# A change to a kernel

A Trainium2 kernel in Tile. Each change is traced through the code before it is run; then its result is given, and at the end why.

## The inputs

From the reference program:

~~~python
kernel_name = 'mk_conv_seq_d2_conv_nhwc128_c3e75e'
~~~

The reference program's inputs, by name, type and shape:

~~~text
x: float32 [8, 128, 128, 128]
L0_conv_w_qkv: float32 [128, 384]
L0_conv_w_out: float32 [128, 128]
L0_conv_b_out: float32 [128]
L0_conv_gamma: float32 [128]
L0_conv_beta: float32 [128]
L1_conv_Win: float32 [128, 512]
L1_conv_conv_w: float32 [256, 1, 3, 3]
L1_conv_conv_b: float32 [256]
L1_conv_Wxproj: float32 [256, 10]
L1_conv_dt_weight: float32 [4, 256, 8]
L1_conv_A_log: float32 [1024, 1]
L1_conv_D_param: float32 [1024]
L1_conv_dt_bias: float32 [1024]
L1_conv_gamma: float32 [256]
L1_conv_beta: float32 [256]
L1_conv_Wout: float32 [256, 128]
~~~

## The kernel

This version passes the check below.

~~~python
from contextlib import ExitStack, contextmanager
import concourse.bass as bass
import concourse.tile as tile
from concourse import mybir
from concourse.masks import make_identity
from concourse._compat import with_exitstack
F32 = mybir.dt.float32
BF16 = mybir.dt.bfloat16
AF = mybir.ActivationFunctionType
ALU = mybir.AluOpType
AX = mybir.AxisListType
PSUM = bass.MemoryType.PSUM
DRAM = bass.MemoryType.DRAM
P = 128
B = 8
H = W = 128
L = H * W
NH, HD = 4, 32
NC2 = 2
R = 8
K = 4
GW = 4
GN = GW * H
NG = W // GW
BK = 4
LATER = 1
CH = 1024
CW = CH // H
NCH = L // CH
EPS0 = 1e-3
EPS1 = 1e-5
NAT, TURN = 0, 1
def split3(nc, parts, x):
    for j in range(3):
        nc.vector.tensor_copy(parts[j], x)
        if j < 2:
            nc.vector.tensor_tensor(x, x, parts[j], ALU.subtract)
def pipeline(n, stages):
    for t in range(n + max(lag for lag, _ in stages)):
        for lag, stage in stages:
            if 0 <= t - lag < n:
                stage(t - lag)
def deepest_first(*stages):
    return [(i, s) for i, s in reversed(list(enumerate(stages)))]
@contextmanager
def in_order(tc):
    bb = tc.nc.cur_bb
    first = len(bb.bb.instructions)
    yield
    assert tc.nc.cur_bb is bb
    info = mybir.DependencyInfo(mybir.DependencyClass.NoSync, mybir.DependencyReason.DATA)
    last = {}
    for i in bb.bb.instructions[first:]:
        if i.engine in last:
            tc.add_manual_dep(i, last[i.engine].name, info, reason="in_order")
        last[i.engine] = i
@with_exitstack
def layer0(ctx: ExitStack, tc, xT, w_qkv, w_out, b_out, gamma, beta, win, x1, zs):
    nc = tc.nc
    const = ctx.enter_context(tc.tile_pool(name="l0c", bufs=1))
    wp = ctx.enter_context(tc.tile_pool(name="l0w", bufs=2))
    sm = ctx.enter_context(tc.tile_pool(name="l0s", bufs=4))
    ps = ctx.enter_context(tc.tile_pool(name="l0p", bufs=6, space=PSUM))
    psc = ctx.enter_context(tc.tile_pool(name="l0pc", bufs=1, space=PSUM))
    ident = const.tile([P, P], F32, name="ident")
    make_identity(nc, ident)
    ones = const.tile([P, P], F32, name="ones")
    nc.vector.memset(ones, 1.0)
    half = const.tile([P, GW], F32, name="half")
    nc.vector.memset(half, -0.5)
    wq = const.tile([P, 3 * P], F32, name="wq")
    nc.sync.dma_start(wq, w_qkv)
    wz = const.tile([P, NC2 * P], F32, name="wz")
    nc.sync.dma_start(wz, win[:, NC2 * P :])
    wo = const.tile([P, P], F32, name="wo")
    nc.sync.dma_start(wo, w_out)
    bb = const.tile([P, GW, P], F32, name="bb")
    for i in range(GW):
        nc.sync.dma_start(bb[:, i, :], b_out.to_broadcast([P, P]))
    gb = const.tile([P, 2], F32, name="gb")
    nc.sync.dma_start(gb[:, 0:1], gamma)
    nc.sync.dma_start(gb[:, 1:2], beta)
    mean = const.tile([P, 2], F32, name="mean")
    nc.vector.tensor_reduce(mean[:, 0:1], wo, AX.X, ALU.add)
    nc.vector.tensor_reduce(mean[:, 1:2], bb[:, 0, :], AX.X, ALU.add)
    nc.vector.tensor_scalar(mean, mean, 1.0 / P, None, ALU.mult)
    nc.vector.tensor_scalar(wo, wo, mean[:, 0:1], None, ALU.subtract)
    nc.vector.tensor_scalar(bb, bb, mean[:, 1:2], None, ALU.subtract)
    xs = [const.tile([P, W, H], F32, name=f"x{i}") for i in range(2)]
    vts, ctxs = [], []
    for i in range(3):
        vt = const.tile([P, GW, P + 1], F32, name=f"vt{i}")
        nc.vector.memset(vt[:, :, P : P + 1], 1.0)
        vts.append(vt)
    for i in range(2):
        cn = const.tile([P, P], F32, name=f"ctxn{i}")
        nc.vector.memset(cn, 0.0)
        ctxs.append(cn)
    total = const.tile([P, P + 1], F32, name="total")
    pc = psc.tile([P, P + 1], F32, name="pc")
    pm = psc.tile([P, 2, P], F32, name="pmx")
    def group(b, g):
        return xs[b % 2][:, g * GW : (g + 1) * GW, :]
    def load(b, pieces=range(8)):
        for i in pieces:
            s = slice(16 * i, 16 * i + 16)
            nc.sync.dma_start(xs[b % 2][:, s, :], xT[b, :, s, :])
    def gate(b):
        turned = b % K >= 2
        more = b + 2 < B
        for g in range(NG):
            v = group(b, g)
            if turned:
                v = wp.tile([P, GW, P], F32, name="v", tag="o", bufs=3)
                nc.vector.tensor_copy(
                    v, xs[b % 2].rearrange("p w h -> p h w")[:, g * GW : (g + 1) * GW, :]
                )
            for c in range(NC2):
                pz = ps.tile([P, GW, P], F32, name="pz", tag="ps")
                nc.tensor.matmul(pz, wz[:, c * P : c * P + P], v, start=True, stop=True)
                z = wp.tile([P, GW, P], F32, name="z", tag="k", bufs=7)
                nc.scalar.activation(z, pz, AF.Silu)
                nc.sync.dma_start(zs[b, c][:, g * GN : g * GN + GN], z.rearrange("p w h -> p (w h)"))
            if more and not turned and g % 4 == 3:
                load(b + 2, [g // 4])
        if more and turned:
            load(b + 2)
    def context(b):
        ks, pks, ms, runs, scales = {}, {}, {}, {}, {}
        def key(g):
            pk = ps.tile([P, GW, P], F32, name="pk", tag="ps")
            nc.tensor.matmul(pk, wq[:, P : 2 * P], group(b, g), start=True, stop=True)
            ks[g] = k = wp.tile([P, GW, P], F32, name="k", tag="k", bufs=7)
            nc.scalar.copy(k, pk)
            pks[g] = pk
        def larger(g):
            pk = pks.pop(g)
            j, i = divmod(g, BK)
            if i == 1:
                runs[j] = run = wp.tile([P, GW, P], F32, name="run")
                nc.vector.tensor_tensor(run, pk, ks[g - 1], ALU.max)
            elif i > 1:
                nc.vector.tensor_tensor(runs[j], pk, runs[j], ALU.max)
            if i == BK - 1:
                run = runs[j]
                nc.vector.tensor_tensor(run[:, 0:2], run[:, 0:2], run[:, 2:4], ALU.max)
                nc.vector.tensor_tensor(run[:, 0], run[:, 0], run[:, 1], ALU.max)
        def fold(g):
            j, i = divmod(g, BK)
            if i < BK - 1:
                return
            run = runs.pop(j)
            turned = ps.tile([P, P], F32, name="pmt", tag="ps")
            nc.tensor.transpose(turned, run[:, 0, :], ident)
            ms[j] = m = sm.tile([P, 1], F32, name="m")
            nc.vector.tensor_reduce(m, turned, AX.X, ALU.max)
            if j:
                nc.vector.tensor_tensor(m, m, ms[j - 1], ALU.max)
                scales[j] = a = sm.tile([P, 1], F32, name="a")
                nc.vector.tensor_tensor(a, ms.pop(j - 1), m, ALU.subtract)
            runs[j] = dg = sm.tile([P, P], F32, name="dg", bufs=2)
            nc.vector.tensor_scalar(dg, ident, m, None, ALU.mult)
        def spread(g):
            j, i = divmod(g, BK)
            if i == BK - 1:
                nc.tensor.matmul(pm[:, j % 2, :], ones, runs.pop(j), start=True, stop=True)
                if j:
                    nc.scalar.activation(scales[j], scales[j], AF.Exp)
        def value(g):
            pv = ps.tile([P, GW, P], F32, name="pv", tag="ps")
            nc.tensor.matmul(pv, wq[:, 2 * P : 3 * P], group(b, g), start=True, stop=True)
            nc.scalar.copy(vts[g % 3][:, :, 0:P], pv)
        def subtract(g):
            mb = pm[:, g // BK % 2 : g // BK % 2 + 1, :]
            nc.vector.tensor_tensor(ks[g], ks[g], mb.to_broadcast([P, GW, P]), ALU.subtract)
        def raise_to(g):
            nc.scalar.activation(ks[g], ks[g], AF.Exp)
        def add(g):
            k = ks.pop(g)
            j, n = divmod(g, BK)
            for i in range(GW):
                nc.tensor.matmul(
                    pc, k[:, i, :], vts[g % 3][:, i, :],
                    start=(n == 0 and i == 0), stop=(n == BK - 1 and i == GW - 1),
                )
            if n < BK - 1:
                return
            if j:
                nc.vector.scalar_tensor_tensor(total, total, scales.pop(j), pc, ALU.mult, ALU.add)
            else:
                nc.vector.tensor_copy(total, pc)
            if g == NG - 1:
                rs = sm.tile([P, 1], F32, name="rs")
                nc.vector.reciprocal(rs, total[:, P : P + 1])
                for h in range(NH):
                    s = slice(HD * h, HD * h + HD)
                    nc.vector.tensor_scalar(
                        ctxs[b % 2][s, s], total[s, s], rs[s, :], HD**-0.5, ALU.mult, ALU.mult
                    )
        return key, larger, fold, spread, value, subtract, raise_to, add
    def attend(b):
        cn = ctxs[b % 2]
        qs, gs, os, vs, ys = {}, {}, {}, {}, {}
        def query(g):
            pq = ps.tile([P, GW * NH, HD], F32, name="pq", tag="ps")
            nc.tensor.matmul(pq, wq[:, 0:P], group(b, g), start=True, stop=True)
            qm = sm.tile([P, GW * NH, 1], F32, name="qm")
            nc.vector.tensor_reduce(qm, pq, AX.X, ALU.max)
            qs[g] = q = wp.tile([P, GW * NH, HD], F32, name="q", bufs=3)
            nc.vector.tensor_tensor(q, pq, qm.to_broadcast([P, GW * NH, HD]), ALU.subtract)
        def exponent(g):
            nc.scalar.activation(qs[g], qs[g], AF.Exp)
        def normalize(g):
            q = qs[g]
            t = sm.tile([P, GW * NH, 1], F32, name="qs")
            nc.vector.tensor_reduce(t, q, AX.X, ALU.add)
            nc.vector.reciprocal(t, t)
            nc.gpsimd.tensor_tensor(q, q, t.to_broadcast([P, GW * NH, HD]), ALU.mult)
        def through_wo(g):
            q = qs.pop(g).rearrange("p (w n) d -> p w (n d)", w=GW)
            pg = ps.tile([P, GW, P], F32, name="pg", tag="ps")
            for i in range(GW):
                nc.tensor.matmul(pg[:, i, :], q[:, i, :], wo, start=True, stop=True)
            gs[g] = gt = wp.tile([P, GW, P], F32, name="gt")
            nc.scalar.copy(gt, pg)
        def through_context(g):
            po = ps.tile([P, GW, P], F32, name="po", tag="ps")
            nc.tensor.matmul(po, cn, gs.pop(g), start=True, stop=True)
            os[g] = o = wp.tile([P, GW, P], F32, name="o", bufs=3)
            nc.vector.tensor_tensor(o, po, bb, ALU.add)
            vs[g] = sq = wp.tile([P, GW, P], F32, name="sq")
            nc.scalar.activation(sq, o, AF.Square)
        def variance(g):
            var = sm.tile([P, GW], F32, name="var")
            nc.vector.tensor_reduce(var, vs[g], AX.X, ALU.add)
            vs[g] = var
        def scale(g):
            var = vs[g]
            nc.gpsimd.tensor_scalar(var, var, 1.0 / P, EPS0, ALU.mult, ALU.add)
            rstd = sm.tile([P, GW, 1], F32, name="rstd")
            nc.gpsimd.tensor_tensor(rstd[:, :, 0], var, half, ALU.pow)
            vs[g] = d = wp.tile([P, GW, P], F32, name="d")
            i3 = ident.rearrange("p (o c) -> p o c", o=1)
            nc.gpsimd.tensor_tensor(
                d, i3.to_broadcast([P, GW, P]), rstd.to_broadcast([P, GW, P]), ALU.mult
            )
        def turn(g):
            o, d = os.pop(g), vs.pop(g)
            ys[g] = pt = ps.tile([P, GW, P], F32, name="pt", tag="ps")
            for i in range(GW):
                nc.tensor.matmul(pt[:, i, :], o[:, i, :], d[:, i, :], start=True, stop=True)
        def finish(g):
            y = wp.tile([P, GW, P], F32, name="x1t")
            nc.scalar.activation(y, ys.pop(g), AF.Identity, bias=gb[:, 1:2], scale=gb[:, 0:1])
            xg = group(b, g)
            nc.gpsimd.tensor_tensor(xg, y, xg, ALU.add)
            if g % 2 == 1:
                t = xs[b % 2][:, (g - 1) * GW : (g + 1) * GW, :].rearrange("p w h -> p (w h)")
                nc.sync.dma_start(x1[b][:, (g - 1) * GN : (g + 1) * GN], t)
        return query, exponent, normalize, through_wo, through_context, variance, scale, turn, finish
    def image(b):
        key = larger = fold = spread = value = subtract = raise_to = add = None
        query = exponent = normalize = through_wo = through_context = None
        variance = scale = turn = finish = None
        later = LATER if b >= 0 else 0
        if b + 1 < B:
            key, larger, fold, spread, value, subtract, raise_to, add = context(b + 1)
        if b >= 0:
            (query, exponent, normalize, through_wo, through_context, variance, scale, turn,
             finish) = attend(b)
        def at(stage, g):
            if stage is not None and 0 <= g < NG:
                stage(g)
        for t in range(later + NG + BK + 2):
            a = t - later
            at(scale, t - 2)
            at(finish, t - 3)
            at(query, t)
            at(through_wo, t - 1)
            at(exponent, t)
            at(subtract, a - BK - 1)
            at(raise_to, a - BK - 1)
            at(key, a)
            at(normalize, t)
            at(fold, a - 1)
            at(value, a - BK - 1)
            at(larger, a)
            at(through_context, t - 1)
            at(add, a - BK - 2)
            at(turn, t - 2)
            at(spread, a - 1)
            at(variance, t - 1)
            if t == 0 and b > 0:
                gate(b - 1)
    with in_order(tc):
        load(0)
        load(1)
        for b in range(-1, B):
            image(b)
        gate(B - 1)
@with_exitstack
def layer1_front(ctx: ExitStack, tc, x1, win, conv_w, conv_b, wxp, d_par, ubs, xds, xps, gts, gs):
    nc = tc.nc
    const = ctx.enter_context(tc.tile_pool(name="l1c", bufs=1))
    big = ctx.enter_context(tc.tile_pool(name="l1b", bufs=1))
    wp = ctx.enter_context(tc.tile_pool(name="l1w", bufs=3))
    pa = ctx.enter_context(tc.tile_pool(name="l1pa", bufs=2, space=PSUM))
    pj = ctx.enter_context(tc.tile_pool(name="l1pj", bufs=1, space=PSUM))
    pm = ctx.enter_context(tc.tile_pool(name="l1pm", bufs=2, space=PSUM))
    ON_PE = ((1, -1), (1, 1))
    ON_ACT = ((-1, -1), (-1, 0), (-1, 1))
    ON_DVE = ((0, -1), (0, 0), (0, 1), (1, 0))
    def tap(dw, dh):
        return 3 * (dh + 1) + dw + 1
    ident = const.tile([P, P], F32, name="ident1")
    make_identity(nc, ident)
    one3 = const.tile([3, P], BF16, name="one3")
    nc.vector.memset(one3, 1.0)
    cw = const.tile([P, NC2, 9], F32, name="cw")
    nc.sync.dma_start(cw, conv_w.rearrange("(c p) t -> p c t", p=P))
    cb = const.tile([P, NC2], F32, name="cb")
    nc.sync.dma_start(cb, conv_b.rearrange("(c p) o -> p (c o)", p=P))
    wx = const.tile([P, NC2, 32], F32, name="wx")
    nc.vector.memset(wx, 0.0)
    nc.sync.dma_start(wx[:, :, 0 : R + 2], wxp.rearrange("(c p) r -> p c r", p=P))
    bsel = const.tile([P, 2, P], F32, name="bsel")
    for hf in range(2):
        nc.vector.tensor_copy(bsel[:, hf, :], ident[:, 32 * hf + R : 32 * hf + R + 1].to_broadcast([P, P]))
    sd = const.tile([P, K, NC2], F32, name="sd")
    nc.sync.dma_start(sd, d_par.rearrange("(k c p) o -> p k (c o)", p=P, c=NC2))
    wi = const.tile([P, NC2, P], F32, name="wi")
    nc.sync.dma_start(wi, win[:, 0 : NC2 * P].rearrange("p (c m) -> p c m", c=NC2))
    wt = const.tile([P, len(ON_PE), NC2, P], F32, name="wt")
    ones = wp.tile([P, P], F32, name="ones1", tag="tb", bufs=4)
    nc.vector.memset(ones, 1.0)
    for j, d in enumerate(ON_PE):
        for c in range(NC2):
            dg = wp.tile([P, P], F32, name="dg1", tag="tb", bufs=4)
            nc.vector.tensor_scalar(dg, ident, cw[:, c, tap(*d) : tap(*d) + 1], None, ALU.mult)
            p = pm.tile([P, P], F32, name="pw", tag="m")
            nc.tensor.matmul(p, ones, dg, start=True, stop=True)
            nc.vector.tensor_tensor(wt[:, j, c, :], wi[:, c, :], p, ALU.mult)
    xins, xbs, xdt = [], [], []
    for i in range(2):
        xi = const.tile([P, CW + 1, H + 2], F32, name=f"xi{i}")
        nc.gpsimd.memset(xi, 0.0)
        xins.append(xi)
        xb = const.tile([P, NC2, CW + 2, H + 2], F32, name=f"xb{i}")
        nc.gpsimd.memset(xb, 0.0)
        xbs.append(xb)
        xd = const.tile([P, 512], F32, name=f"xd{i}")
        nc.gpsimd.memset(xd, 0.0)
        xdt.append(xd)
    ures = big.tile([P, NC2, L], F32, name="ures")
    uturn = ures.rearrange("p c (w h) -> p c h w", h=H)
    inner = slice(1, H + 1)
    N = B * NCH
    SEQ = (4, 6, 5, 7, 0, 1, 2, 3)
    def place_of(n):
        return SEQ[n // NCH % B], n % NCH
    accs, sums, pxs, prs, pbs, gls, dus = {}, {}, {}, {}, {}, {}, {}
    def load(n):
        b, g = place_of(n)
        x = xins[n % 2]
        cols = CW + 1 if g < NCH - 1 else CW
        src = x1[b].rearrange("c (w h) -> c w h", h=H)[:, g * CW : g * CW + cols, :]
        nc.sync.dma_start(x[:, 0:cols, inner], src)
        if g == NCH - 1:
            nc.gpsimd.memset(x[:, CW, :], 0.0)
    def project(n, c):
        pxs[n, c] = px = pj.tile([P, CW, H], F32, name="pxb", tag="pj")
        for hf in range(2):
            nc.tensor.matmul(
                px[:, hf * 4 : hf * 4 + 4, :], wi[:, c, :], xins[n % 2][:, hf * 4 : hf * 4 + 4, inner],
                start=True, stop=True,
            )
    def place(n, c):
        g = n % NCH
        xb, old = xbs[n % 2], xbs[(n - 1) % 2]
        nc.scalar.copy(xb[:, c, 1 : CW + 1, inner], pxs.pop((n, c)))
        if g == 0:
            nc.gpsimd.memset(xb[:, c, 0, :], 0.0)
        else:
            nc.scalar.copy(old[:, c, CW + 1, inner], xb[:, c, 1, inner])
            nc.scalar.copy(xb[:, c, 0, inner], old[:, c, CW, inner])
        if g == NCH - 1:
            nc.gpsimd.memset(xb[:, c, CW + 1, :], 0.0)
    def at(n, c, dw, dh):
        return xbs[n % 2][:, c, 1 + dw : 1 + dw + CW, 1 + dh : 1 + dh + H]
    def taps_pe(n, c):
        accs[n, c] = acc = pa.tile([P, CW, H], F32, name="acc", tag="acc")
        for hf in range(2):
            s = slice(hf * 4, hf * 4 + 4)
            for j, (dw, dh) in enumerate(ON_PE):
                x = xins[n % 2][:, hf * 4 + dw : hf * 4 + dw + 4, 1 + dh : 1 + dh + H]
                nc.tensor.matmul(acc[:, s, :], wt[:, j, c, :], x, start=(j == 0), stop=(j == len(ON_PE) - 1))
    def taps_act(n, c):
        for j, d in enumerate(ON_ACT):
            if j:
                t = wp.tile([P, CW, H], F32, name="tap", tag="tb", bufs=4)
            else:
                t = wp.tile([P, CW, H], F32, name="tap", tag="ta", bufs=2)
            nc.scalar.activation(t, at(n, c, *d), AF.Copy, scale=cw[:, c, tap(*d) : tap(*d) + 1])
            if j:
                nc.gpsimd.tensor_tensor(sums[n, c], sums[n, c], t, ALU.add)
            else:
                sums[n, c] = t
    def taps_dve(n, c):
        acc = accs[n, c]
        nc.vector.tensor_tensor(acc, sums.pop((n, c)), acc, ALU.add)
        for d in ON_DVE:
            nc.vector.scalar_tensor_tensor(
                acc, at(n, c, *d), cw[:, c, tap(*d) : tap(*d) + 1], acc, ALU.mult, ALU.add
            )
    def silu(n, c):
        g = n % NCH
        u = ures[:, c, g * CH : g * CH + CH]
        nc.scalar.activation(u, accs.pop((n, c)).rearrange("p w h -> p (w h)"), AF.Silu, bias=cb[:, c : c + 1])
    def rows(n):
        g = n % NCH
        prs[n] = p = pm.tile([2 * 32, 512], F32, name="pr", tag="m")
        for c in range(NC2):
            for hf in range(2):
                u = ures[:, c, g * CH + hf * 512 : g * CH + hf * 512 + 512]
                nc.tensor.matmul(p[32 * hf : 32 * hf + 32, :], wx[:, c, :], u, start=(c == 0), stop=(c == NC2 - 1))
    def keep_rows(n):
        b, g = place_of(n)
        t = xdt[n % 2]
        nc.scalar.copy(t[0:64, :], prs.pop(n))
        for hf in range(2):
            s = slice(g * CH + hf * 512, g * CH + hf * 512 + 512)
            nc.sync.dma_start(xds[b][:, s], t[32 * hf : 32 * hf + R + 2, :])
    def spread(n, hf):
        pbs[n, hf] = p = pm.tile([P, 1, 512], F32, name="pb", tag="m")
        nc.tensor.matmul(p[:, 0, :], bsel[:, hf, :], xdt[n % 2], start=True, stop=True)
    def by_b(n):
        b, g = place_of(n)
        dst = ubs[b, NAT].rearrange("c p l -> p c l")
        for hf in range(2):
            s = slice(g * CH + hf * 512, g * CH + hf * 512 + 512)
            u = ures[:, :, s]
            nc.vector.tensor_tensor(u, u, pbs.pop((n, hf)).to_broadcast([P, NC2, 512]), ALU.mult)
            nc.sync.dma_start(dst[:, :, s], u)
    def sums_at(n, c):
        b, g = place_of(n)
        i = NCH - 1 - g if b // 2 % 2 == 1 else g
        if b >= 4:
            return gts[b % 2, c, :, i].rearrange("p e q -> p (e q)")
        return gs[b % 2, c][:, i * CH : i * CH + CH]
    def load_sum(n, c):
        b, g = place_of(n)
        if b // 2 != 2:
            gls[n, c] = gl = wp.tile([P, CH], F32, name="gl", tag="d", bufs=2)
            if b // 2 == 0:
                nc.sync.dma_start(gl.rearrange("p (e q) -> p e q", e=NCH), gts[b % 2, c, :, :, g])
            else:
                nc.sync.dma_start(gl, sums_at(n, c))
    def sum_d(n):
        b, g = place_of(n)
        s = b // 2
        for c in range(NC2):
            t = wp.tile([P, CH], F32, name="du", tag="tb", bufs=4)
            u, dst = ures[:, c, g * CH : g * CH + CH], t
            if s >= 2:
                u = u.rearrange("p (w i h) -> p w i h", w=CW, h=8)
                dst = t.rearrange("p (i w h) -> p w i h", w=CW, h=8)
            nc.scalar.activation(dst, u, AF.Copy, scale=sd[:, s, c : c + 1])
            if s == 0:
                gl = gls.pop((n, c)).rearrange("p (e h) -> p h e", h=8)
                tw = t.rearrange("p (w h) -> p w h", w=CW)
                nc.gpsimd.tensor_tensor(tw, tw, gl, ALU.add)
            elif s != 2:
                gl = gls.pop((n, c))
                nc.gpsimd.tensor_tensor(gl, gl, t[:, ::-1] if s % 2 == 1 else t, ALU.add)
                t = gl
            dus[n, c] = t
    def store_sum(n, c):
        nc.sync.dma_start(sums_at(n, c), dus.pop((n, c)))
    half = (R + 2) // 2
    xws = {}
    def load_rows(b, i):
        r = slice(i * half, i * half + half)
        xws[b, i] = x = wp.tile([P, half, H], F32, name="xw", tag="tc", bufs=2)
        nc.sync.dma_start(x, xds[b].rearrange("r (w h) -> w r h", h=H)[:, r, :])
    def split(b, i):
        r = slice(i * half, i * half + half)
        x = xws.pop((b, i))
        pt = pj.tile([P, half, P], F32, name="ptx", tag="pj")
        for j in range(half):
            nc.tensor.transpose(pt[:, j, :], x[:, j, :], ident)
        y = wp.tile([P, half, W], F32, name="xh", tag="tc", bufs=2)
        nc.scalar.copy(y, pt)
        for order, v in ((TURN, y), (NAT, x)):
            q = wp.tile([P, 3, half, P], BF16, name="parts", tag="tb", bufs=4)
            split3(nc, [q[:, j] for j in range(3)], v)
            dst = xps[b, order].rearrange("j r (a e) -> a j r e", e=P)
            for j in range(3):
                nc.sync.dma_start(dst[:, j, r, :], q[:, j])
    def turn(dst):
        for c in range(NC2):
            for i in range(NCH):
                k = NCH * c + i
                t = wp.tile([P, CW, W], F32, name="turned", tag="tc" if k % 3 == 2 else "tb", bufs=2 if k % 3 == 2 else 4)
                copy = nc.scalar.copy if k % 5 in (1, 3) else nc.vector.tensor_copy
                copy(t, uturn[:, c, i * CW : i * CW + CW, :])
                nc.sync.dma_start(dst[c][:, i * CH : i * CH + CH], t.rearrange("p h w -> p (h w)"))
    def step(n):
        live, then, later, before = 0 <= n < N, 0 <= n + 1 < N, 0 <= n + 2 < N, 1 <= n <= N
        b, g = place_of(n)
        if live:
            taps_dve(n, 0)
        if before:
            keep_rows(n - 1)
        if then:
            project(n + 1, 1)
            place(n + 1, 1)
        if live:
            taps_pe(n, 1)
        if later:
            load(n + 2)
        if before:
            for c in range(NC2):
                store_sum(n - 1, c)
        if live:
            for c in range(NC2):
                load_sum(n, c)
        if before:
            for hf in range(2):
                spread(n - 1, hf)
        if before and g == 0:
            by_b(n - 1)
            turn(ubs[place_of(n - 1)[0], TURN])
        if then:
            taps_act(n + 1, 0)
        if live:
            silu(n, 0)
        if then:
            taps_pe(n + 1, 0)
        if later:
            project(n + 2, 0)
        if live:
            taps_dve(n, 1)
        if then:
            taps_act(n + 1, 1)
        if before and g != 0:
            by_b(n - 1)
        if live:
            silu(n, 1)
        if later:
            place(n + 2, 0)
        if live:
            rows(n)
            sum_d(n)
        if n >= NCH and g in (1, 2):
            split(place_of(n - NCH)[0], g - 1)
        if n >= NCH and g in (0, 1):
            load_rows(place_of(n - NCH)[0], g)
    with in_order(tc):
        for n in range(-2, N + 1):
            step(n)
        for i in range(2):
            if i == 1:
                load_rows(SEQ[-1], 1)
            split(SEQ[-1], i)
@with_exitstack
def layer1_scan(ctx: ExitStack, tc, ubs, xps, zs, gs, dtw, dtb, a_log, gamma, beta, w_out, out):
    nc = tc.nc
    const = ctx.enter_context(tc.tile_pool(name="l2c", bufs=1))
    big = ctx.enter_context(tc.tile_pool(name="l2b", bufs=1))
    wp = ctx.enter_context(tc.tile_pool(name="l2w", bufs=3))
    sm = ctx.enter_context(tc.tile_pool(name="l2s", bufs=4))
    px = ctx.enter_context(tc.tile_pool(name="l2px", bufs=3, space=PSUM))
    pe = ctx.enter_context(tc.tile_pool(name="l2pe", bufs=1, space=PSUM))
    dram = ctx.enter_context(tc.tile_pool(name="l2d", bufs=1, space=DRAM))
    tc.strict_bb_all_engine_barrier()
    sa = const.tile([P, K, NC2], F32, name="sa")
    nc.sync.dma_start(sa, a_log.rearrange("(k c p) o -> p k (c o)", p=P, c=NC2))
    nc.scalar.activation(sa, sa, AF.Exp)
    nc.vector.tensor_scalar(sa, sa, -1.0, None, ALU.mult)
    D2 = 2 * P
    wparts = dram.tile([3, R, K, D2], BF16, name="wparts")
    bparts = dram.tile([3, K, D2], BF16, name="bparts")
    for dst, src, rows in ((wparts, dtw.rearrange("k r d -> r k d"), R), (bparts, dtb.rearrange("o (k d) -> o k d", d=D2), 1)):
        x = wp.tile([rows, K, D2], F32, name="w32", tag="sp", bufs=3)
        nc.sync.dma_start(x, src)
        q = wp.tile([rows, 3, K, D2], BF16, name="w16", tag="ub", bufs=4)
        split3(nc, [q[:, j] for j in range(3)], x)
        for j in range(3):
            if rows == 1:
                nc.sync.dma_start(dst[j : j + 1], q[:, j])
            else:
                nc.sync.dma_start(dst[j], q[:, j])
    NR = R + 2
    half = const.tile([P, GW, 2], F32, name="half2")
    nc.vector.memset(half, -0.5)
    rws, dws = [], []
    for i in range(3):
        t = const.tile([P, CH], BF16, name=f"rows{i}")
        nc.gpsimd.memset(t, 0.0)
        nc.gpsimd.memset(t[64:96, :], 1.0)
        rws.append(t)
    for i in range(2):
        t = const.tile([P, D2], BF16, name=f"dtw{i}")
        nc.gpsimd.memset(t, 0.0)
        dws.append(t)
    csel = const.tile([P, P], BF16, name="csel")
    nc.gpsimd.memset(csel, 0.0)
    nc.gpsimd.memset(csel[96:99, :], 1.0)
    wg = const.tile([P, NC2, P], F32, name="wg")
    nc.sync.dma_start(wg, w_out.rearrange("(c p) m -> p c m", p=P))
    gb = const.tile([P, 2, NC2], F32, name="gb2")
    nc.sync.dma_start(gb[:, 0, :], gamma.rearrange("(c p) o -> p (c o)", p=P))
    nc.sync.dma_start(gb[:, 1, :], beta.rearrange("(c p) o -> p (c o)", p=P))
    means = wp.tile([P, P], F32, name="means", tag="r", bufs=2)
    nc.vector.memset(means, 1.0 / (NC2 * P))
    mean = const.tile([P, 32], F32, name="mean2")
    nc.vector.memset(mean, 0.0)
    nc.vector.memset(mean[:, 0:1], 1.0 / (NC2 * P))
    sel = const.tile([P, NC2, 2], F32, name="sel")
    nc.vector.memset(sel, 0.0)
    for j in range(2):
        for hf in range(2):
            at = 32 * (2 * j + hf)
            nc.vector.memset(sel[at : at + 1, hf, j : j + 1], 1.0)
    pb = pe.tile([P, P], F32, name="pbw", tag="pt")
    for c in range(NC2):
        bt = wp.tile([P, P], F32, name="bt", tag="z", bufs=5)
        nc.vector.tensor_copy(bt, gb[:, 1, c : c + 1].to_broadcast([P, P]))
        nc.tensor.matmul(pb, bt, wg[:, c, :], start=(c == 0), stop=(c == NC2 - 1))
    bw = const.tile([P, P], F32, name="bw")
    nc.vector.tensor_copy(bw, pb)
    for c in range(NC2):
        nc.vector.tensor_scalar(wg[:, c, :], wg[:, c, :], gb[:, 0, c : c + 1], None, ALU.mult)
    pb = pe.tile([P, P], F32, name="pbm", tag="pt")
    for c in range(NC2):
        nc.tensor.matmul(pb, means, wg[:, c, :], start=(c == 0), stop=(c == NC2 - 1))
    for c in range(NC2):
        nc.vector.tensor_tensor(wg[:, c, :], wg[:, c, :], pb, ALU.subtract)
    y = big.tile([P, NC2, L], F32, name="y")
    yturn = y.rearrange("p c (w h) -> p c h w", h=H)
    class Slot:
        def __init__(self, n, o, s):
            self.o, self.s = o, s
            self.b, self.k = o // 4 + 2 * s, o % 4
            self.back = self.k % 2 == 1
            self.order = NAT if self.k >= 2 else TURN
            self.dt_image, dt_dir = 2 * self.k + self.b // 4, self.b % 4
            self.dt_order = NAT if dt_dir >= 2 else TURN
            self.dt_turned_back = self.back != (dt_dir % 2 == 1)
            self.y_turned = (self.order == TURN) != (s >= 2)
            self.y_back = s % 2 == 1
            self.dw = dws[n % 2]
        def weights(self):
            w = self.dw
            for i in range(3):
                for j in range(3):
                    at = NR * (3 * j + i)
                    nc.sync.dma_start(w[at : at + R, :], wparts[j, :, self.k, :])
            nc.sync.dma_start(w[9 * NR : 9 * NR + 3, :], bparts[:, self.s, :])
        def at(self, i):
            return NCH - 1 - i if self.back else i
        def y_at(self, i, hf):
            m = 2 * self.at(i) + hf
            if self.y_back:
                m = 2 * NCH - 1 - m
            if self.y_turned:
                v = yturn[:, :, m * GW : m * GW + GW, :]
            else:
                v = y[:, :, m * GN : m * GN + GN].rearrange("p c (a b) -> p c a b", b=H)
            return v[:, :, ::-1, ::-1] if self.y_back else v
    units = []
    for o in range(B):
        for s in ([3, 0, 1, 2] if o % 4 < 2 else [1, 2, 3, 0]):
            sl = Slot(len(units) // NCH, o, s)
            units += [(sl, i) for i in range(NCH)]
    ubt, sp, da, st = {}, {}, {}, {}
    def fill_y(o, m):
        nc.sync.dma_start(y[:, :, m * CH : m * CH + CH], gs[o // 4].rearrange("c p l -> p c l")[:, :, m * CH : m * CH + CH])
    def load_rows(n):
        sl, i = units[n]
        m = sl.at(i)
        if i == 0:
            sl.weights()
        rw = rws[n % 3]
        md = NCH - 1 - m if sl.dt_turned_back else m
        src = xps[sl.dt_image, sl.dt_order].rearrange("j r l -> (j r) l")
        for j in range(3):
            nc.sync.dma_start(rw[3 * NR * j : 3 * NR * j + 3 * NR, :], src[:, md * CH : md * CH + CH])
        nc.sync.dma_start(rw[96:99, :], xps[sl.b, sl.order, :, R + 1, m * CH : m * CH + CH])
    def load(n):
        sl, i = units[n]
        m = sl.at(i)
        ubt[n] = wp.tile([P, NC2, CH], F32, name="ubt", tag="ub", bufs=4)
        nc.sync.dma_start(ubt[n], ubs[sl.b, sl.order].rearrange("c p l -> p c l")[:, :, m * CH : m * CH + CH])
    def delta(n, c):
        sl, i = units[n]
        rw = rws[n % 3]
        da[n, c] = p = px.tile([P, CH], F32, name="px")
        for hf in range(2):
            if sl.dt_turned_back:
                src = rw[:, (1 - hf) * 512 : (1 - hf) * 512 + 512][:, ::-1]
            else:
                src = rw[:, hf * 512 : hf * 512 + 512]
            nc.tensor.matmul(p[:, hf * 512 : hf * 512 + 512], sl.dw[:, c * P : c * P + P], src, start=True, stop=True)
    def soften(n, c):
        sp[n, c] = t = wp.tile([P, CH], F32, name="sp", tag="sp", bufs=3)
        nc.scalar.activation(t, da[n, c], AF.Softplus)
    def decay(n, c):
        sl, i = units[n]
        nc.scalar.activation(da[n, c], sp[n, c], AF.Exp, scale=sa[:, sl.s, c : c + 1])
    def weigh(n, c):
        nc.gpsimd.tensor_tensor(ubt[n][:, c, :], ubt[n][:, c, :], sp.pop((n, c)), ALU.mult)
    def scan(n, c):
        sl, i = units[n]
        x, e = da[n, c], ubt[n][:, c, :]
        start = 0.0 if i == 0 else st[n - 1][:, c : c + 1]
        if sl.back:
            nc.vector.tensor_tensor_scan(e[:, ::-1], x[:, ::-1], e[:, ::-1], start, ALU.mult, ALU.add)
        else:
            nc.vector.tensor_tensor_scan(e, x, e, start, ALU.mult, ALU.add)
    def state(n):
        sl, i = units[n]
        st.pop(n - 1, None)
        if i < NCH - 1:
            st[n] = t = sm.tile([P, NC2], F32, name="state")
            at = 0 if sl.back else CH - 1
            nc.vector.tensor_reduce(t, ubt[n][:, :, at : at + 1], AX.X, ALU.max)
    cps, ts = {}, {}
    def spread(n, hf, tag):
        cps[n, hf] = p = pe.tile([P, 1, GN], F32, name="pc", tag=tag)
        nc.tensor.matmul(p[:, 0, :], csel, rws[n % 3][:, hf * 512 : hf * 512 + 512], start=True, stop=True)
    def emit(n, hf):
        sl, i = units[n]
        h = ubt[n][:, :, hf * 512 : hf * 512 + 512]
        c = cps.pop((n, hf)).to_broadcast([P, NC2, GN])
        if hf == 0:
            da.pop((n, 0))
            p = da.pop((n, 1))
        if hf == 1:
            nc.vector.tensor_tensor(h, h, c, ALU.mult)
        elif sl.y_turned:
            ts[n] = p.rearrange("p (c b a) -> p c b a", c=NC2, a=GW)
            t = p.rearrange("p (c b a) -> p c a b", c=NC2, a=GW)
            split = "p c (a b) -> p c a b"
            nc.vector.tensor_tensor(t, h.rearrange(split, b=H), c.rearrange(split, b=H), ALU.mult)
        else:
            t = p.rearrange("p (c q) -> p c q", c=NC2)
            ts[n] = t.rearrange("p c (a b) -> p c a b", b=H)
            nc.vector.tensor_tensor(t, h, c, ALU.mult)
    def gather(n):
        sl, i = units[n]
        v = sl.y_at(i, 0)
        if sl.y_turned:
            v = v.rearrange("p c a b -> p c b a")
        nc.vector.tensor_tensor(v, v, ts.pop(n), ALU.add)
    def add(n):
        sl, i = units[n]
        h = ubt.pop(n)[:, :, 512:].rearrange("p c (a b) -> p c a b", b=H)
        v = sl.y_at(i, 1)
        for c in range(NC2):
            nc.gpsimd.tensor_tensor(v[:, c], v[:, c], h[:, c], ALU.add)
    zt, rst, pts = {}, {}, {}
    def piece(m, hf):
        return y[:, :, (2 * m + hf) * GN : (2 * m + hf + 1) * GN]
    def mirrored(o, m, hf):
        p = 2 * m + hf
        return 2 * NCH - 1 - p if o % 2 == 1 else p
    def fetch(o, m, hf):
        zt[m, hf] = z = wp.tile([P, NC2, GN], F32, name="z", bufs=5)
        p = mirrored(o, m, hf)
        nc.sync.dma_start(z, zs[o].rearrange("c p l -> p c l")[:, :, p * GN : p * GN + GN])
    def gate(o, m, hf):
        z, ym = zt[m, hf], piece(m, hf)
        nc.vector.tensor_tensor(z, ym[:, :, ::-1] if o % 2 == 1 else ym, z, ALU.mult)
        nc.scalar.activation(ym, z, AF.Square)
    def moments(o, m):
        pm = pe.tile([P, GN], F32, name="pm", tag="pt")
        for c in range(NC2):
            for j in range(2):
                for hf in range(2):
                    at = 32 * (2 * j + hf)
                    v = piece(m, hf) if j else zt[m, hf]
                    nc.tensor.matmul(pm[at : at + 32, :], mean, v[:, c, :], start=(c == 0), stop=(c == NC2 - 1))
        if o + 1 < B:
            fill_y(o + 1, m)
        sr = wp.tile([P, GN], F32, name="sr", bufs=1)
        nc.scalar.copy(sr, pm)
        pts[m] = p = pe.tile([P, GW, NC2, 2], F32, name="pq", tag="pt")
        for w in range(GW):
            nc.tensor.matmul(p[:, w], sr[:, w * H : w * H + H], sel, start=True, stop=True)
    def deviation(o, m):
        mv = sm.tile([P, GW, NC2, 2], F32, name="mv")
        nc.vector.tensor_copy(mv, pts.pop(m))
        rst[m] = rstd = sm.tile([P, GW, NC2], F32, name="rstd")
        nc.vector.tensor_tensor(rstd, mv[:, :, :, 0], mv[:, :, :, 0], ALU.mult)
        nc.vector.tensor_tensor(rstd, mv[:, :, :, 1], rstd, ALU.subtract)
        nc.vector.tensor_scalar(rstd, rstd, 0.0, EPS1, ALU.max, ALU.add)
        nc.gpsimd.tensor_tensor(rstd, rstd, half, ALU.pow)
    def project(o, m, hf):
        z = zt.pop((m, hf))
        pts[m, hf] = po = pe.tile([P, GW, P], F32, name="po", tag="pt")
        for w in range(GW):
            for c in range(NC2):
                nc.tensor.matmul(po[:, w, :], z[:, c, w * H : w * H + H], wg[:, c, :], start=(c == 0), stop=(c == NC2 - 1))
    def store(o, m, hf):
        po, rstd = pts.pop((m, hf)), rst[m]
        r = wp.tile([P, GW, P], F32, name="r", bufs=2)
        for w in range(GW):
            nc.vector.scalar_tensor_tensor(r[:, w, :], po[:, w, :], rstd[:, w, hf : hf + 1], bw, ALU.mult, ALU.add)
        s = slice(mirrored(o, m, hf) * GW, mirrored(o, m, hf) * GW + GW)
        dst = out[o].rearrange("a e c -> e a c") if o % 4 >= 2 else out[o]
        nc.sync.dma_start(dst[:, s, :], r)
    after = {}
    for o in range(B):
        last = 2 * (o * K + K - 1) * NCH
        for j in range(NCH):
            m = NCH - 1 - j if o % 2 == 1 else j
            t = last + 6 + 13 * j // 4
            for lag, stage, args in (
                (-4, fetch, (0,)), (-4, fetch, (1,)), (-2, gate, (0,)), (-1, gate, (1,)), (0, moments, ()),
                (1, deviation, ()), (1, project, (0,)), (2, store, (0,)), (2, project, (1,)), (3, store, (1,)),
            ):
                after.setdefault(t + lag, []).append((stage, (o, m) + args))
    busy = {t + i for t, todo in after.items() for s, _ in todo if s not in (fetch, gate) for i in range(3)}
    def tail(t):
        for stage, args in after.pop(t, []):
            stage(*args)
    for m in range(NCH):
        fill_y(0, NCH - 1 - m)
    N = len(units)
    def step(n):
        live = 0 <= n < N
        then = n + 1 < N
        before = 1 <= n <= N
        if before:
            emit(n - 1, 0)
            if 2 * n in busy:
                spread(n - 1, 1, "pc")
            emit(n - 1, 1)
            gather(n - 1)
        if n + 2 < N:
            load_rows(n + 2)
        if live:
            for c in range(NC2):
                decay(n, c)
            for c in range(NC2):
                weigh(n, c)
        if then:
            delta(n + 1, 0)
        tail(2 * n)
        if live:
            for c in range(NC2):
                scan(n, c)
            state(n)
        if then:
            soften(n + 1, 0)
            delta(n + 1, 1)
            soften(n + 1, 1)
        if live:
            spread(n, 0, "pc")
            if 2 * n + 2 not in busy:
                spread(n, 1, "pt")
        tail(2 * n + 1)
        if before:
            add(n - 1)
        if n + 3 < N:
            load(n + 3)
    with in_order(tc):
        for n in range(2):
            load_rows(n)
        for n in range(3):
            load(n)
        for c in range(NC2):
            delta(0, c)
            soften(0, c)
        for n in range(N + 20):
            step(n)
    assert not after and not ubt and not zt
@with_exitstack
def tile_kernel(ctx: ExitStack, tc, a, out):
    dram = ctx.enter_context(tc.tile_pool(name="dram", bufs=1, space=DRAM))
    x1 = dram.tile([B, P, L], F32, name="x1")
    ubs = dram.tile([B, 2, NC2, P, L], F32, name="ubs")
    xds = dram.tile([B, R + 2, L], F32, name="xds")
    xps = dram.tile([B, 2, 3, R + 2, L], BF16, name="xps")
    zs = dram.tile([B, NC2, P, L], F32, name="zs")
    gts = dram.tile([2, NC2, P, NCH, NCH, CW * CW], F32, name="gts")
    gs = dram.tile([2, NC2, P, L], F32, name="gs")
    layer0(
        tc, a["x"], a["L0_conv_w_qkv"], a["L0_conv_w_out"], a["L0_conv_b_out"],
        a["L0_conv_gamma"], a["L0_conv_beta"], a["L1_conv_Win"], x1, zs,
    )
    layer1_front(
        tc, x1, a["L1_conv_Win"], a["L1_conv_conv_w"], a["L1_conv_conv_b"], a["L1_conv_Wxproj"],
        a["L1_conv_D_param"], ubs, xds, xps, gts, gs,
    )
    layer1_scan(
        tc, ubs, xps, zs, gs, a["L1_conv_dt_weight"], a["L1_conv_dt_bias"], a["L1_conv_A_log"],
        a["L1_conv_gamma"], a["L1_conv_beta"], a["L1_conv_Wout"], out,
    )
_ROWS = ("L0_conv_b_out", "L1_conv_dt_bias")
_COLUMNS = (
    "L0_conv_gamma", "L0_conv_beta", "L1_conv_conv_b", "L1_conv_A_log", "L1_conv_D_param",
    "L1_conv_gamma", "L1_conv_beta",
)
def _laid_out(name, v):
    if name == "x":
        return v.transpose(0, 3, 2, 1)
    if name == "L1_conv_dt_weight":
        return v.transpose(0, 2, 1)
    if name == "L1_conv_conv_w":
        return v.reshape(v.shape[0], 9)
    if name in _ROWS:
        return v.reshape(1, -1)
    if name in _COLUMNS:
        return v.reshape(-1, 1)
    return v
def kernel(**inputs):
    import numpy as np
    import concourse.bacc as bacc
    from concourse.bass_utils import run_bass_kernel_spmd
    nc = bacc.Bacc("TRN2", target_bir_lowering=False, num_devices=1)
    arrays, args = {}, {}
    for name, v in inputs.items():
        v = np.ascontiguousarray(_laid_out(name, np.asarray(v)))
        arrays[f"in_{name}"] = v
        args[name] = nc.dram_tensor(f"in_{name}", v.shape, mybir.dt.from_np(v.dtype), kind="ExternalInput").ap()
    out = nc.dram_tensor("out_0", (B, H, W, P), F32, kind="ExternalOutput").ap()
    with tile.TileContext(nc) as tc:
        tile_kernel(tc, args, out)
    r = run_bass_kernel_spmd(nc, [arrays], core_ids=[0])
    return r.results[0]["out_0"]
~~~

## The check

Each version is built for the chip and then run in the instruction-level simulator with its race detector on. The run must end, and the outputs must be finite and agree with the reference within bounds. A version can fail by a data race, a semaphore race, a deadlock, NaN or inf, wrong values, a read of memory that it has not written, or a refusal by the build. The simulator fills memory that was never written with NaN and refuses most reads of bytes that still belong to an earlier tile. Tile gives a tile its slot at its first write; tiles of one tag take their slots in the order in which the code first writes them, while other ready work may be reordered; a deadlock over slots is found when the kernel is built.

## Change 1, to the kernel above

~~~diff
--- before.py
+++ after.py
@@ -649,6 +649,7 @@
             self.dt_turned_back = self.back != (dt_dir % 2 == 1)
             self.y_turned = (self.order == TURN) != (s >= 2)
             self.y_back = s % 2 == 1
+            self.place = n % K
             self.dw = dws[n % 2]
         def weights(self):
             w = self.dw
@@ -674,8 +675,9 @@
             sl = Slot(len(units) // NCH, o, s)
             units += [(sl, i) for i in range(NCH)]
     ubt, sp, da, st = {}, {}, {}, {}
-    def fill_y(o, m):
-        nc.sync.dma_start(y[:, :, m * CH : m * CH + CH], gs[o // 4].rearrange("c p l -> p c l")[:, :, m * CH : m * CH + CH])
+    def add_d(o, m):
+        v = y[:, :, m * CH : m * CH + CH]
+        nc.gpsimd.dma_start(v, gs[o // 4].rearrange("c p l -> p c l")[:, :, m * CH : m * CH + CH], accum_op=ALU.add)
     def load_rows(n):
         sl, i = units[n]
         m = sl.at(i)
@@ -733,12 +735,18 @@
         sl, i = units[n]
         h = ubt[n][:, :, hf * 512 : hf * 512 + 512]
         c = cps.pop((n, hf)).to_broadcast([P, NC2, GN])
-        if hf == 0:
-            da.pop((n, 0))
-            p = da.pop((n, 1))
+        if sl.place == 0:
+            v = sl.y_at(i, hf)
+            split = "p c (a b) -> p c a b"
+            nc.vector.tensor_tensor(v, h.rearrange(split, b=H), c.rearrange(split, b=H), ALU.mult)
+            if hf == 1:
+                ubt.pop(n)
+            return
         if hf == 1:
             nc.vector.tensor_tensor(h, h, c, ALU.mult)
-        elif sl.y_turned:
+            return
+        p = da.pop((n, 1))
+        if sl.y_turned:
             ts[n] = p.rearrange("p (c b a) -> p c b a", c=NC2, a=GW)
             t = p.rearrange("p (c b a) -> p c a b", c=NC2, a=GW)
             split = "p c (a b) -> p c a b"
@@ -765,15 +773,17 @@
     def mirrored(o, m, hf):
         p = 2 * m + hf
         return 2 * NCH - 1 - p if o % 2 == 1 else p
-    def fetch(o, m, hf):
-        zt[m, hf] = z = wp.tile([P, NC2, GN], F32, name="z", bufs=5)
-        p = mirrored(o, m, hf)
-        nc.sync.dma_start(z, zs[o].rearrange("c p l -> p c l")[:, :, p * GN : p * GN + GN])
-    def gate(o, m, hf):
+    def fetch(o, m):
+        for hf in range(2):
+            zt[m, hf] = z = wp.tile([P, NC2, GN], F32, name="z", bufs=5)
+            p = mirrored(o, m, hf)
+            nc.sync.dma_start(z, zs[o].rearrange("c p l -> p c l")[:, :, p * GN : p * GN + GN])
+    def gate(o, m, hf, eng):
         z, ym = zt[m, hf], piece(m, hf)
-        nc.vector.tensor_tensor(z, ym[:, :, ::-1] if o % 2 == 1 else ym, z, ALU.mult)
-        nc.scalar.activation(ym, z, AF.Square)
-    def moments(o, m):
+        eng.tensor_tensor(z, ym[:, :, ::-1] if o % 2 == 1 else ym, z, ALU.mult)
+    def square(m, hf):
+        nc.scalar.activation(piece(m, hf), zt[m, hf], AF.Square)
+    def moments(m):
         pm = pe.tile([P, GN], F32, name="pm", tag="pt")
         for c in range(NC2):
             for j in range(2):
@@ -781,24 +791,28 @@
                     at = 32 * (2 * j + hf)
                     v = piece(m, hf) if j else zt[m, hf]
                     nc.tensor.matmul(pm[at : at + 32, :], mean, v[:, c, :], start=(c == 0), stop=(c == NC2 - 1))
-        if o + 1 < B:
-            fill_y(o + 1, m)
-        sr = wp.tile([P, GN], F32, name="sr", bufs=1)
+        pts[m, "rows"] = pm
+    def keep(m):
+        pm = pts[m, "rows"]
+        pts[m, "rows"] = sr = wp.tile([P, GN], F32, name="sr", bufs=1)
         nc.scalar.copy(sr, pm)
+    def to_tokens(m):
+        sr = pts.pop((m, "rows"))
         pts[m] = p = pe.tile([P, GW, NC2, 2], F32, name="pq", tag="pt")
         for w in range(GW):
             nc.tensor.matmul(p[:, w], sr[:, w * H : w * H + H], sel, start=True, stop=True)
-    def deviation(o, m):
+    def variance(m):
         mv = sm.tile([P, GW, NC2, 2], F32, name="mv")
         nc.vector.tensor_copy(mv, pts.pop(m))
         rst[m] = rstd = sm.tile([P, GW, NC2], F32, name="rstd")
         nc.vector.tensor_tensor(rstd, mv[:, :, :, 0], mv[:, :, :, 0], ALU.mult)
         nc.vector.tensor_tensor(rstd, mv[:, :, :, 1], rstd, ALU.subtract)
         nc.vector.tensor_scalar(rstd, rstd, 0.0, EPS1, ALU.max, ALU.add)
-        nc.gpsimd.tensor_tensor(rstd, rstd, half, ALU.pow)
-    def project(o, m, hf):
+    def deviation(m):
+        nc.gpsimd.tensor_tensor(rst[m], rst[m], half, ALU.pow)
+    def project(m, hf, bank):
         z = zt.pop((m, hf))
-        pts[m, hf] = po = pe.tile([P, GW, P], F32, name="po", tag="pt")
+        pts[m, hf] = po = bank.rearrange("p (w e) -> p w e", w=GW)
         for w in range(GW):
             for c in range(NC2):
                 nc.tensor.matmul(po[:, w, :], z[:, c, w * H : w * H + H], wg[:, c, :], start=(c == 0), stop=(c == NC2 - 1))
@@ -810,61 +824,78 @@
         s = slice(mirrored(o, m, hf) * GW, mirrored(o, m, hf) * GW + GW)
         dst = out[o].rearrange("a e c -> e a c") if o % 4 >= 2 else out[o]
         nc.sync.dma_start(dst[:, s, :], r)
-    after = {}
+    leaving, summed = {}, {}
     for o in range(B):
-        last = 2 * (o * K + K - 1) * NCH
         for j in range(NCH):
             m = NCH - 1 - j if o % 2 == 1 else j
-            t = last + 6 + 13 * j // 4
-            for lag, stage, args in (
-                (-4, fetch, (0,)), (-4, fetch, (1,)), (-2, gate, (0,)), (-1, gate, (1,)), (0, moments, ()),
-                (1, deviation, ()), (1, project, (0,)), (2, store, (0,)), (2, project, (1,)), (3, store, (1,)),
-            ):
-                after.setdefault(t + lag, []).append((stage, (o, m) + args))
-    busy = {t + i for t, todo in after.items() for s, _ in todo if s not in (fetch, gate) for i in range(3)}
-    def tail(t):
-        for stage, args in after.pop(t, []):
-            stage(*args)
-    for m in range(NCH):
-        fill_y(0, NCH - 1 - m)
+            leaving[(o + 1) * K * NCH + j] = o, m
+            summed[((o + 1) * K - 1) * NCH + j + 3] = o, m
     N = len(units)
     def step(n):
         live = 0 <= n < N
         then = n + 1 < N
         before = 1 <= n <= N
+        now, last, soon, fresh = (leaving.get(n + i) for i in (0, -1, 1, 2))
         if before:
             emit(n - 1, 0)
-            if 2 * n in busy:
-                spread(n - 1, 1, "pc")
+            if units[n - 1][0].place:
+                gather(n - 1)
             emit(n - 1, 1)
-            gather(n - 1)
         if n + 2 < N:
             load_rows(n + 2)
+        if now:
+            for hf in range(2):
+                square(now[1], hf)
+            moments(now[1])
+        if last:
+            for hf in range(2):
+                store(*last, hf)
         if live:
             for c in range(NC2):
                 decay(n, c)
             for c in range(NC2):
                 weigh(n, c)
+        if soon:
+            gate(*soon, 0, nc.gpsimd)
         if then:
             delta(n + 1, 0)
-        tail(2 * n)
-        if live:
+        if now:
+            keep(now[1])
+            to_tokens(now[1])
+        if live:
+            scan(n, 0)
+            da.pop((n, 0))
+        if then:
+            delta(n + 1, 1)
+        if live:
+            scan(n, 1)
+            state(n)
+        if now:
+            variance(now[1])
+        if then:
             for c in range(NC2):
-                scan(n, c)
-            state(n)
-        if then:
-            soften(n + 1, 0)
-            delta(n + 1, 1)
-            soften(n + 1, 1)
+                soften(n + 1, c)
+        if soon:
+            gate(*soon, 1, nc.vector)
         if live:
             spread(n, 0, "pc")
-            if 2 * n + 2 not in busy:
-                spread(n, 1, "pt")
-        tail(2 * n + 1)
-        if before:
+            spread(n, 1, "pt")
+        if now:
+            p = da.pop((n, 1)) if live else px.tile([P, CH], F32, name="px")
+            for hf in range(2):
+                project(now[1], hf, p[:, hf * 512 : hf * 512 + 512])
+        elif live and units[n][0].place == 0:
+            da.pop((n, 1))
+        if before and units[n - 1][0].place:
             add(n - 1)
+        if now:
+            deviation(now[1])
+        if n in summed:
+            add_d(*summed[n])
         if n + 3 < N:
             load(n + 3)
+        if fresh:
+            fetch(*fresh)
     with in_order(tc):
         for n in range(2):
             load_rows(n)
@@ -873,9 +904,9 @@
         for c in range(NC2):
             delta(0, c)
             soften(0, c)
-        for n in range(N + 20):
+        for n in range(N + NCH + 1):
             step(n)
-    assert not after and not ubt and not zt
+    assert not da and not ubt and not zt
 @with_exitstack
 def tile_kernel(ctx: ExitStack, tc, a, out):
     dram = ctx.enter_context(tc.tile_pool(name="dram", bufs=1, space=DRAM))
~~~

### Trace

1. Hunks in order.
- `self.place = n % K`: new field, 0..3.
- `fill_y` goes; `add_d` is a Pool-queue DMA with `accum_op=ALU.add`, from `gs` into SBUF `y`.
- `emit`: a slot with place 0 writes the product straight into `y` and pops `ubt`. Other places keep the PSUM scratch `da[n,1]`.
- `fetch` takes both halves; `gate` takes an engine; `square`, `keep`, `to_tokens`, `variance` and `deviation` are split out.
- `project` writes into a given PSUM region instead of a `pt` tile.
- `after` and `busy` become `leaving` and `summed`; `step` is reordered; the trip count is `N + NCH + 1`.

2. Which slots have place 0? `Slot(len(units) // NCH, o, s)` gives n = 4o + index, so place 0 is the first in each image's list: s=3 for o%4<2, s=1 otherwise. For k=0,1 the order is TURN and s>=2, so `y_turned` is False. For k=2,3 the order is NAT and s=1, False again. `y_back` is True in both. NCH is 16. With o even, m = 31-(2i+hf), which is chunk 15-i. With o odd, at(i) = 15-i and m = 1+2i-hf, which is chunk i. Both halves over 16 trips cover all of `y`, so the missing initial fill leaves no unwritten byte: units 0..15 write it at steps 1..16, before place 1 first reads it at step 17.

3. Does the overwrite hit chunks of the old image still needed? `leaving[(o+1)*K*NCH + j]` gives m=j for even o and 15-j for odd o. The next image, of opposite parity, writes chunk i or 15-i respectively: the same order. For o=0: gate at step 63+j, square and moments at step 64+j, overwrite by `emit(64+j)` at step 65+j. At j=0 these are 63, 64, 65; at j=15, 78, 79, 80. The read always stands earlier in the code, and Tile orders the write after it. The projection reads `z`, not `y`.

4. Is a chunk complete at its gate? The last slot has s=2 (TURN, unturned) or s=0 (NAT, unturned), and `y_back` is False, so its chunks are i for even o and 15-i for odd o, the same as m. Image 0: unit 48+j gathers and adds at step 49+j; `summed` places `add_d` at 51+j; the gate comes at 63+j. For j=15 the steps are 64, 66, 78, and chunk 15 is overwritten only at 80. For o=7 the final key is 514, below the 529 trips. Each chunk gets exactly one D term per image, after the place 0 overwrite, so nothing is lost or doubled.

5. Is the accumulating DMA legal and ordered? The Trainium skill's DMA page allows accumulation only on the GpSimd path, which is where it is issued; both sides are F32, and the innermost runs are 1024 elements. That page also warns that another accumulate's or a plain DMA's write that lands between an accumulate's read and its write of the same bytes is lost. Here the previous accessors are `gather` on DVE and `add` on Pool for that chunk, and the next is `gate`; all are traced accesses of `y`, so Tile places semaphores on both sides. The source `gs[o//4]` is final before the scan, with the same index as the removed fill. No element of the destination is named twice.

6. New operands in `emit`: `h` is SBUF, `c` is PSUM, the output is reversed SBUF of shape [P,2,4,128]. Only one PSUM tensor input. Shapes agree: `split` gives a=4, b=128. `gate(..., 0, nc.gpsimd)` touches `y` and `z`, both SBUF. The pow in `deviation` has SBUF operands too. No Pool instruction reaches PSUM.

7. PSUM slots. `px` has 3 slots of two banks. Tile sequence: (n,0), (n,1), (n+1,0), (n+1,1). The last reuses the slot of (n,0). Its last reader is `scan(n, 0)`, now printed before `delta(n + 1, 1)`. `delta(n+2,0)` at step n+1 reuses the slot of (n,1). With place nonzero, `gather(n)` at step n+1 comes earlier. On leaving steps the live unit 64(o+1)+j has place 0, so its `emit` needs no scratch; `project` fills (n,1) after `scan(n,1)`, and `store(*last, hf)` at step n+1 precedes `delta(n+2,0)`. No cycle in that order. For image 0, steps 0..15 pop through the `elif`.

8. Could projection flags clear anything live? Each hf is its own 2 KiB bank; the four w groups run one after another, start at c=0, stop at c=1. A later start clears bits, not finished data. The decay values in those banks are dead after `scan(n,1)`. Good.

9. Tag `pt`, one slot. Step n: `emit(n-1,1)` reads the previous spread, then pm is written, `keep` copies it, pq is written, `variance` reads it, and finally `spread(n,1,"pt")`. Each first write follows the earlier tile's last read. `pc` alternates spread(n,0) and emit(n,0). In each engine's forced order no instruction waits on a later one: PE's `to_tokens` waits for ACT `keep`, behind square and decay; PE's delta(n+1,1) waits for DVE scan(n,0), behind decay and weigh.

10. SBUF rings. `z` has 5 slots: during step n two for now and two for soon. `fetch(*fresh)` comes after `project` has popped the two of now, so six are never needed. `ub`, 4 slots: `load(n+3)` reuses the slot of n-1, whose last accessor is `add(n-1)` or, at place 0, `emit`. `sp`, 3 slots: weigh(n) consumes both before soften(n+1). `rstd`, 4 slots: held for one step. `sr`, one slot: pq's matmuls read it before the next step's `keep`. `rws[(n+2)%3]` is that of n-1, whose spreads all stand in step n-1 now.

11. The end. Unit 511 has place 3: (511,0) is popped at step 511, (511,1) by emit at 512, so `now` there takes a fresh `px` tile under the same name as delta's. Steps 512..527 project, the last store is at 528, and the range ends at 528. `fetch` for step 527 runs at 525. `assert not da and not ubt and not zt` holds: place 0 pops `ubt` at hf=1, others in `add`. Conditions indexing `units[n - 1]` are guarded by `before`.

12. Values: for odd images `gate` reverses `ym`, and `square` writes in z's order into the same piece, which `moments` reads as before. The keys (m,hf), (m,"rows") and m do not collide, and variance precedes pow, which precedes the next step's store. Moving the D term to the end changes only rounding.

13. Weighing. No fault was found. The riskiest new access is the accumulate into `y` by `add_d`; it is closed by the key `((o + 1) * K - 1) * NCH + j + 3`, two steps past the last `add` and twelve before the gate. Next comes `project` into the decay banks, closed by `store(*last, hf)` standing ahead of `delta(n + 1, 0)`. The remaining doubt is how the builder and race detector take an accumulating DMA into SBUF, which the printed lines cannot show. The forecast is a pass.

Verdict before the run: it passes the check (chance of passing: 85 in 100).

### Result

The version passed the check. It also gave the right result on a Trainium2 chip.

## Why change 1 passed

A near version deadlocked:

~~~text
DeadlockException: Deadlock detected!
Tile r_31285 (needed by I-31286, InstTensorScalarPtr from kernel.py::823) is waiting for a slot of tag 'r' (without tag= or offset=, a tile's tag is its name) of pool 'l2w' (bufs=2); all of that tag's slots are held by r_31195, r_31201.
Tile z_31182 (needed by I-31183, InstDMACopy from kernel.py::780) is waiting for a slot of tag 'z' (without tag= or offset=, a tile's tag is its name) of pool 'l2w' (bufs=5); all of that tag's slots are held by z_31062, z_31064, z_31100, z_31102, z_31180.
[cut]
~~~

From that version to this one:

~~~diff
--- before.py
+++ after.py
@@ -836,5 +836,5 @@
         then = n + 1 < N
         before = 1 <= n <= N
-        now, last, soon, fresh = (leaving.get(n + i) for i in (0, -1, 1, 3))
+        now, last, soon, fresh = (leaving.get(n + i) for i in (0, -1, 1, 2))
         if before:
             emit(n - 1, 0)
@@ -844,6 +844,4 @@
         if n + 2 < N:
             load_rows(n + 2)
-        if fresh:
-            fetch(*fresh)
         if now:
             for hf in range(2):
@@ -897,4 +895,6 @@
         if n + 3 < N:
             load(n + 3)
+        if fresh:
+            fetch(*fresh)
     with in_order(tc):
         for n in range(2):
~~~

The easiest place to break is the `z` ring, `bufs=5`, filled through the in-order sync queue. In this version chunk j of image 0 is fetched at the end of step 62+j and projected in step 64+j. Its second half is tile 2j+1 and reuses tile 2j-4, the first half of chunk j-2, which `project` read earlier in that same step. `fetch(*fresh)`, standing after `project` with offset 2, therefore never waits on a later step.

The near version fetched chunk j in step 61+j, after only the emits, `gather` and `load_rows` of that step, so on the sync queue behind `load_rows` alone. At step 65 the second half of chunk 4 needs a slot of chunk 2, projected only in step 66. The message shows it: `z_31182` waits behind two pairs and `z_31180`. The output DMAs of step 65's `store` sit behind that fetch on the sync queue, so `r_31195` and `r_31201` stay held. Step 66's `store` needs `r_31285`. It stands on DVE before `scan(n, 1)`, whose input bank `project` overwrites. So the project that would free `z` waits for the store, and the store waits for the fetch.

The step numbers come from the code and the tile names from the message; that step 65 is the one reported is likely. The deciding rule is the code's `in_order` together with the slot counts. The build found the deadlock, so the near version gave no program.

The trace in hindsight. The forecast was right. Step 10 decided it: `fetch(*fresh)` after `project`, so "six are never needed"; the recount in code order gives at most four held at once. It did not examine the `r` ring (two slots, freed by sync DMAs), which is the other half of the near version's cycle. Step 13's open doubt, how an accumulating DMA into SBUF is taken, is settled for this use: the build and race detector accepted it and the chip gave the right result. No step rested on left-out lines.

To carry over. When a prefetch moves in a kernel with forced engine order, check that the slot it reuses is freed by an instruction of the same or an earlier step, and that no output DMA queued behind it frees a slot which that release depends on.
